# A change to a kernel

A Trainium2 kernel in raw Bass. Each change is traced through the code before it is run; then its result is given, and at the end why.

## The inputs

From the reference program:

~~~python
kernel_name = 'mk_conv_preact_d4_conv_nchw64_r2_c9aec5'
~~~

The reference program's inputs, by name, type and shape:

~~~text
x: float32 [4, 32, 96, 96]
L0_conv_w_qkv: float32 [96, 32]
L0_conv_rel_h: float32 [1, 14, 1, 4]
L0_conv_rel_w: float32 [1, 1, 14, 4]
L1_conv_W_ih: float32 [512, 32]
L1_conv_W_hh: float32 [512, 128]
L1_conv_b_ih: float32 [512]
L1_conv_b_hh: float32 [512]
L1_conv_W_lin: float32 [32, 128]
L1_conv_b_lin: float32 [32]
L2_conv_p_w: float32 [18, 32, 3, 3]
L2_conv_p_b: float32 [18]
L2_conv_m_w: float32 [9, 32, 3, 3]
L2_conv_m_b: float32 [9]
L2_conv_conv_w: float32 [32, 32, 3, 3]
L3_conv_M: float32 [8, 8]
~~~

## The kernel

This version passes the check below. Parts that the changes do not touch are left out, as marked.

~~~python
import itertools
from contextlib import ExitStack
import concourse.bass as bass
from concourse import mybir
F32 = mybir.dt.float32
BF16 = mybir.dt.bfloat16
I32 = mybir.dt.int32
U32 = mybir.dt.uint32
ALU = mybir.AluOpType
ACT = mybir.ActivationFunctionType
AX = mybir.AxisListType
P = 128
B, C, H, W = 4, 32, 96, 96
J = 4
R = H // J
HALO = 3
XR = R + 2 * HALO
GN_EPS = 1e-5
BLOCK = 8
WIN = BLOCK + 2 * HALO
HEADS = 4
D = C // HEADS
NB = 6
KEYS = WIN * WIN
HKEYS = KEYS // 2
HWIN = WIN // 2
QS = BLOCK * BLOCK
SCOLS = NB * BLOCK + 2 * HALO
NTERM = 6
ROWS = NTERM * 2 * D
NT = R // BLOCK
NG = 2 * NT
NU = NG * J
KR = 4
SLOTS = (3, 2, 2, 2)
# ... lines 36 to 39 left out
HID = 128
CHUNKS = ((0, 8), (8, 24), (24, 48), (48, 96))
CHUNK = max(b - a for a, b in CHUNKS)
LIN = 8
# ... lines 44 to 46 left out
HIST = 16
NTAP = 9
PADW = W + 2
NOFF = 2 * NTAP
NOUT = NOFF + NTAP
BLK = 32
NCOL = W // BLK
TROWS = R + 2
NROWS = TROWS + 1
# ... lines 56 to 58 left out
OFFSET_ROWS = ((4, 8, 8, 4), (8, 8, 8), (8, 8, 8), (8, 8, 8))
CHUNK_OF = [(p, sum(rows[:m]), rows[m]) for p, rows in enumerate(OFFSET_ROWS) for m in range(len(rows))]
CHUNKS_UPTO = [sum(len(rows) for rows in OFFSET_ROWS[:p]) for p in range(B + 1)]
UNITS = R * NCOL
UNIT_AT = [(n, u) for n, (_, _, rows) in enumerate(CHUNK_OF) for u in range(rows * NCOL)]
GUNITS = NCOL
NGRP = UNITS // GUNITS
GN = GUNITS * BLK
ADDS = 2
NADD = NGRP // ADDS
SLOTS2 = 4
RING = 6
# ... lines 71 to 77 stand in the diff
NPAIR = W // PAIR
FIRST = 4
HALVES = ((0, FIRST), (FIRST, NPAIR))
USES = ((("q", 0), ("o", 0), ("o", 1)), (("k", 0), ("k", 1)), (("v", 0), ("v", 1)), (("v", 2),))
# ... lines 82 to 84 left out
    kind, i = USES[b][s]
    of = {"q": G + 2, "k": G + 2, "v": G + 1, "o": G - 1}[kind]
# ... lines 87 to 105 left out
MISC = misc_order()
# ... lines 107 to 116 left out
    due, done = [], 0
    for n, upto in stages:
        due += [PARTS * done + PARTS * (upto - done) * (i + 1) // n for i in range(n)]
        done = upto
    return due
def first_point(due, units):
    return next(i for i, n in enumerate(due) if n >= PARTS * units)
def convolution_points(due):
    convolve_at, add_at = [], []
    for k in range(B * NGRP):
        at = first_point(due, GUNITS * (k + 1)) + 2
        if k % ADDS == 0 and k:
            at = max(at, add_at[-1] + 1)
        convolve_at.append(at)
        if k % ADDS == ADDS - 1:
            add_at.append(at + 2)
    return convolve_at, add_at
# ... lines 134 to 181 stand in the diff
    w_q, w_k, w_v, rel, head_mask, head_rows, ones_rows = l0
    w_ih, w_hh, b_ih, b_hh, w_lin, b_lin = l1
# ... lines 184 to 189 stand in the diff
    ctx = ExitStack()
    with ctx:
        def sb(name, shape, dt=F32, where=ctx):
            return where.enter_context(nc.sbuf_tensor(name, shape, dt))
        def sem(name):
            return ctx.enter_context(nc.semaphore(name))
        x = sb("x", [P, B, XR, W])
        ident = sb("ident", [P, P])
# ... lines 198 to 204 left out
        wa = sb("wa", [P, 4 * HID], BF16)
        wb = sb("wb", [P, 4 * HID], BF16)
        bw = sb("bw", [P, 4 * HID], BF16)
        blin = sb("blin", [P, 1])
        wout = sb("wout", [P, NTAP, J * C])
        obias = sb("obias", [P, 1])
# ... lines 211 to 216 stand in the diff
        var = sb("var", [P, 1])
        std = sb("std", [P, 1])
# ... lines 219 to 255 left out
            sig = sb("sig", [HID, 3, W], where=a1)
            gc = sb("gc", [HID, 2, W], where=a1)
            prod = sb("prod", [HID, 2, W], where=a1)
            tcell = sb("tcell", [HID, W], where=a1)
            hist = sb("hist", [HID, HIST, W], where=a1)
            ones = sb("ones", [96, 2 * W], BF16, where=a1)
            whh = sb("whh", [HID, 4 * HID], where=a1)
            wlin = sb("wlin", [HID, C], where=a1)
        with ExitStack() as a2:
            near = sb("near", [P, NROWS, PADW + 1], where=a2)
# ... lines 266 to 276 left out
            mask = sb("mask", [P, CH, NTAP], where=a2)
            mx0 = sb("mx0", [P, CH, NTAP], where=a2)
            mx1 = sb("mx1", [P, CH, NTAP], where=a2)
# ... lines 280 to 295 stand in the diff
        bank = [bank0[:, :]] + [gates_all[:, 512 * i:512 * (i + 1)] for i in range(4)] + [b[:, :] for b in last]
        out_ps = [bank[0][:, ADDS * GN * i:ADDS * GN * (i + 1)] for i in range(2)]
        mean_ps = bank[0][:, 2 * ADDS * GN:2 * ADDS * GN + 1]
# ... lines 299 to 304 left out
        gate = [bank[1 + n][:, 0:2 * W] for n in range(4)]
        warm_ps = bank[7][:, 0:2 * W]
        weight_ps = bank[5][:, 0:GUNITS * NTAP * 4]
        sum_ps = bank[5][:, GUNITS * NTAP * 4:GUNITS * NTAP * 4 + NTAP * C].rearrange("p (n c) -> p n c", c=C)
        lin_ps = [bank[5 if p == 0 else 7][:, 0:LIN * R] for p in range(B)]
        turn_ps = bank[1:5]
# ... lines 311 to 318 stand in the diff
        later_in = sem("later_in")
# ... lines 320 to 377 left out
        if_act = sem("if_act")
# ... lines 379 to 381 left out
        o_act = sem("o_act")
# ... lines 383 to 395 left out
        tab_stored = sem("tab_stored")
        off_done = sem("off_done")
        off_out = sem("off_out")
        raw_done = sem("raw_done")
        mask_done = sem("mask_done")
        chain = sem("chain")
# ... lines 402 to 407 left out
        samp_turned = sem("samp_turned")
        convolved = sem("convolved")
        rows_added = sem("rows_added")
        dense_consts_in = sem("dense_consts_in")
# ... lines 412 to 420 stand in the diff
        dense_read = sem("dense_read")
        dense_summed = sem("dense_summed")
# ... lines 423 to 428 left out
        MATH = 21
# ... lines 430 to 432 left out
        def wait(eng, s, value):
            if value > 0:
                eng.wait_ge(s, value)
        def windows_of(strip_rows):
            (part, parts), (row, rows), (col, _) = strip_rows.ap
# ... lines 438 to 443 stand in the diff
            def load_x(p):
                for i in range(3):
                    rows = slice((0, 11, 19)[i], (11, 19, XR)[i])
                    sp.dma_start(x[:, p, rows, :], x_in[p, :, rows, :]).then_inc(x_loaded[p][i], 16)
# ... lines 448 to 505 left out
            def sequence_parts(p):
# ... lines 507 to 509 left out
                for k, (first, last) in enumerate(CHUNKS):
                    n = len(CHUNKS) * p + k
                    sp.wait_ge(part_ready, n + 1)
                    sp.dma_start(x_parts[:, :, first:last, :], part[:, :, 0:last - first, :]).then_inc(parts_out, 16)
                    sp.wait_ge(parts_out, 16 * (n + 1))
# ... lines 515 to 520 stand in the diff
                sp.dma_start(x[C:P, p, HALO - 1, :], x[0:P - C, p, HALO + R - 1, :]).then_inc(halo_in, 16)
                sp.dma_start(x[0:P - C, p, HALO + R, :], x[C:P, p, HALO, :]).then_inc(halo_in, 16)
                sp.dma_start(cw[:, :, :].rearrange("p t o -> p (t o)"), conv_w).then_inc(taps_in, 16)
                sp.dma_start(base[:, :, :].rearrange("p u n -> p (u n)"), pix_base).then_inc(base_in, 16)
                rows_of = tables[p].rearrange("(s j r) k -> s j r k", s=PADW, j=J)
                for a, b, copies in TSTORES:
# ... lines 527 to 540 stand in the diff
                    sp.dma_start(out[p, :, BS * r:BS * (r + 1), :], image(p)[:, BS * r:BS * (r + 1), :]).then_inc(out_stored, 16)
            load_x(0)
            for dst, src in ((trows[:, :], tile_rows), (ccols[:, :], cell_cols)):
                sp.dma_start(dst, src).then_inc(dense_consts_in, 16)
# ... lines 545 to 549 left out
            for p in range(B):
                attention(p)
                sequence_parts(p)
                if p == 0:
# ... lines 554 to 560 stand in the diff
        @block.gpsimd
        def _(pool):
            n = 0
            def then(ins):
                nonlocal n
                ins.then_inc(pool_step, 1)
                n += 1
                pool.wait_ge(pool_step, n)
# ... lines 569 to 626 left out
        def _(act):
# ... lines 628 to 742 left out
            def lstm(p):
                def cast_part(k, i):
# ... lines 745 to 750 left out
                    act.activation(part[:, i, 0:T], xn[:, 0:T], ACT.Copy).then_inc(part_cast, 1)
                normalise()
                if p == 0:
                    act.wait_ge(later_in, 16 * 4)
# ... lines 755 to 760 stand in the diff
                    if p == 0:
                        act.wait_ge(f_done, tt + 1)
                        act.activation(sig[:, 0, :], gate[0][:, h:h + W], ACT.Sigmoid).then_inc(f_act, 1)
                        act.wait_ge(g_done, tt + 1)
                        act.activation(gc[:, 0, :], gate[1][:, h:h + W], ACT.Tanh).then_inc(g_act, 1)
                        act.wait_ge(i_done, tt + 1)
                        act.activation(sig[:, 1, :], gate[2][:, late:late + W], ACT.Sigmoid).then_inc(i_act, 1)
                        act.wait_ge(o_done, tt + 1)
# ... lines 769 to 785 stand in the diff
                                   bias=shift[:, p % 2, 2:3], scale=rstd[:, p % 2, 2:3]).then_inc(near_ready, 1)
                def copy_rows(i):
                    rows = TURNS[i]
                    act.wait_ge(tab_turned, len(TURNS) * p + i + 1)
                    act.activation(tab[:, :, rows[0]:rows[-1] + 1, :].rearrange("p j r k -> p r j k"),
                                   turn_ps[i % 4][0:PADW, 0:2 * P * len(rows)].rearrange("p (r j k) -> p r j k", j=J, k=2 * C),
                                   ACT.Copy).then_inc(tab_copied, 1)
# ... lines 793 to 810 left out
                for i in range(EARLY):
# ... lines 812 to 823 stand in the diff
                    wait(act, row_turned, n - 1)
                    rows = x[:, p, HALO + BS * r:HALO + BS * (r + 1), :].rearrange("p h (c w) -> p c h w", w=PAIR)
                    act.activation(xr[:, r % 2].rearrange("p c (h w) -> p c h w", w=PAIR), rows, ACT.Identity,
                                   bias=shift[:, p % 2, 3:4], scale=rstd[:, p % 2, 3:4]).then_inc(row_normed, 1)
                def evacuate(r):
                    n = NT * p + r
                    act.wait_ge(row_turned, n + 1)
                    wait(act, row_multiplied, n - 1)
                    for i, (a, b) in enumerate(HALVES):
                        act.activation(xt[:, r % 2, a:b, :], t_ps[i][:, 0:P * (b - a)].rearrange("p (c n) -> p c n", n=P),
# ... lines 834 to 880 stand in the diff
            gn_count = 0
# ... lines 882 to 907 left out
            def record(p, kind, k, pixels):
                nonlocal records_made
                to = conv_stats[:, p, 6 * k:6 * k + 6] if kind == 3 else stats[:, p % 2, kind, 6 * k:6 * k + 6]
# ... lines 911 to 922 stand in the diff
                    ins.then_inc(dense_chain, 1)
                    k += 1
                    dve.wait_ge(dense_chain, k)
                if d == 0:
                    dve.wait_ge(dense_consts_in, 32)
                then(dve.tensor_scalar(cell[:, :, :], left, float(CELL + 1), None, ALU.is_ge))
                for a in range(2, CELLS):
                    then(dve.scalar_tensor_tensor(out=cell[:, :, :], in0=left, scalar=float(CELL * a + 1), in1=cell[:, :, :],
# ... lines 931 to 939 stand in the diff
                then(dve.scalar_tensor_tensor(out=hat, in0=hat, scalar=-1.0, in1=hat, op0=ALU.mult, op1=ALU.max))
                then(dve.tensor_scalar(hat, hat, -1.0, 1.0, ALU.mult, ALU.add))
                then(dve.scalar_tensor_tensor(out=hat, in0=hat, scalar=0.0, in1=mask[:, here, :].rearrange("p u n -> p (u n)").unsqueeze(2).to_broadcast(
# ... lines 943 to 957 stand in the diff
                g = ORDINAL[uu]
                slot, (chunk, at) = g % RING, UNIT_AT[uu]
                if uu % GUNITS == 0:
                    wait(dve, weighted, 2 * g)
# ... lines 962 to 971 left out
            def add_corners(uu):
# ... lines 973 to 977 left out
                dve.tensor_tensor(sum_ps, sum_ps, got[:, slot, :, 2 * C:3 * C], ALU.add).then_inc(corners_added, 1)
                dve.wait_ge(corners_added, 2 * g + 1)
                dve.tensor_tensor(sum_ps, sum_ps, got[:, slot, :, C:2 * C], ALU.add).then_inc(corners_added, 1)
            def turn(uu):
# ... lines 982 to 988 stand in the diff
                    wait(dve, samp_turned, uu)
                    dve.tensor_tensor(samp[:, :, :], sum_ps, got[:, g % RING, :, 0:C], ALU.add).then_inc(reduced, 1)
                    dve.wait_ge(reduced, g + 1)
                    of = samp[:, :, :]
# ... lines 993 to 995 left out
            def add_rows(n):
                p, k = n // NADD, n % NADD
                dve.wait_ge(convolved, ADDS * (n + 1))
                rows = image(p)[:, ADDS * k:ADDS * (k + 1), :].rearrange("p h w -> p (h w)")
                dve.tensor_tensor(rows, out_ps[n % 2], rows, ALU.add).then_inc(rows_added, 1)
                dve.wait_ge(rows_added, n + 1)
                record(p, 3, k, rows)
            def point():
# ... lines 1004 to 1011 stand in the diff
                        weigh(parts_done // PARTS)
# ... lines 1013 to 1023 left out
            def attention(p):
# ... lines 1025 to 1085 left out
                def add_attention(G, i):
# ... lines 1087 to 1097 left out
                    if G % 2 == 1 and i == 1:
                        dve.wait_ge(x_added, n + 1)
                        for k in range(2):
                            half = top + BLOCK // 2 * k
                            record(p, 1, 2 * (G // 2) + k, image(p)[:, half:half + BLOCK // 2, :].rearrange("p h w -> p (h w)"))
# ... lines 1103 to 1108 stand in the diff
                    dve.wait_ge(x_loaded[p][i // 2], 16)
                    record(p, 0, i, image(p)[:, 4 * i:4 * i + 4, :].rearrange("p h w -> p (h w)"))
# ... lines 1111 to 1180 left out
                        load_strip(G + 3)
# ... lines 1182 to 1187 stand in the diff
                    if k >= 1:
                        dve.wait_ge(parts_out, 16 * n)
                    dve.tensor_scalar(xn[:, 0:last - first], image(p).rearrange("p f t -> p t f")[:, first:last, :],
                                      mean[:, p % 2, 1:2], rstd[:, p % 2, 1:2], ALU.subtract, ALU.mult).then_inc(y_ready, 1)
# ... lines 1192 to 1219 left out
                for t in range(W):
# ... lines 1221 to 1239 left out
                    for k, at in ((2, 1), (3, 9)):
                        if t == at:
                            columns(k)
                        if t == at + 2:
# ... lines 1244 to 1250 stand in the diff
                dve.tensor_scalar(x[0:C, p, HALO - 1, :], x[0:C, p, HALO - 1, :], 0.0, mean[0:C, p % 2, 2:3],
                                  ALU.mult, ALU.add).then_inc(near_pads, 1)
                dve.tensor_scalar(x[P - C:P, p, HALO + R:HALO + R + 2, :], x[P - C:P, p, HALO + R:HALO + R + 2, :], 0.0,
# ... lines 1254 to 1263 left out
            def pixel_math(n):
# ... lines 1265 to 1267 left out
                def then(ins):
                    nonlocal k
                    ins.then_inc(chain, 1)
                    k += 1
                    dve.wait_ge(chain, k)
# ... lines 1273 to 1298 left out
                for q, (mxq, fy) in enumerate(((mx0, rest), (mx0, frac), (mx1, rest), (mx1, frac))):
                    dve.tensor_tensor(weight[:, n % SLOTS2, 0:N, :, q], mxq[:, 0:N, :], fy[:, 0:N, NTAP:NOFF], ALU.mult).then_inc(chain, 1)
# ... lines 1301 to 1308 stand in the diff
            def transform(p):
                def add(r):
# ... lines 1311 to 1334 left out
        @block.tensor
        def _(pe):
# ... lines 1337 to 1343 stand in the diff
                pe.wait_ge(gn_aggr, i + 1)
                pe.matmul(mean_ps, quart[:, :], mv[:, 0:1], start=True, stop=True).then_inc(gn_mean, 1)
# ... lines 1346 to 1348 left out
            def convolve(k):
                n = k // ADDS
                pe.wait_ge(samp_turned, GUNITS * (k + 1))
                if k % ADDS == 0:
                    wait(pe, rows_added, n)
                at = GN * (k % ADDS)
# ... lines 1355 to 1390 stand in the diff
                point_count += 1
                while fills_done < FILL_AT[i]:
# ... lines 1393 to 1549 left out
            def lstm(p):
                def both_inputs(first):
# ... lines 1552 to 1554 left out
                    wait(pe, o_act, W * p + first)
# ... lines 1556 to 1571 stand in the diff
                def inputs(first, last, gates):
                    for k, (begin, _) in enumerate(CHUNKS):
# ... lines 1574 to 1611 left out
                if p == 0:
                    pe.wait_ge(weights_ready, 1)
# ... lines 1614 to 1619 stand in the diff
                else:
                    both_inputs(0)
                for t in range(W):
# ... lines 1623 to 1633 left out
                    if t % LIN == 0 and t > 0:
# ... lines 1635 to 1641 stand in the diff
                def turn(i):
# ... lines 1643 to 1650 left out
                def offsets(n):
# ... lines 1652 to 1655 left out
                    for half in range(2):
                        wait(pe, off_out, 2 * (n - 1) + half + 1)
                        for tap in range(NTAP):
                            top = first + rows // 2 * half + tap // 3
                            mm = pe.matmul(off_ps[half][:, 0:rows // 2 * W], cw[:, tap, :],
                                           near[:, top:top + rows // 2, tap % 3:tap % 3 + W], start=(tap == 0), stop=(tap == NTAP - 1))
# ... lines 1662 to 1679 stand in the diff
                    pe.wait_ge(row_normed, n + 1)
                    wait(pe, turned_out, 2 * n)
# ... lines 1682 to 1685 left out
                def multiply(r):
# ... lines 1687 to 1689 left out
                    for c in range(NPAIR):
                        i = c // FIRST
                        mm = pe.matmul(o_ps[i][:, P * (c - FIRST * i):P * (c - FIRST * i + 1)], xt[:, r % 2, c, :], kron[:, :],
# ... lines 1693 to 1699 stand in the diff
                        turn(r + 1)
# ... lines 1701 to 1707 left out
            for p in range(B):
# ... lines 1709 to 1715 stand in the diff
            transform(2)
            points(REST[1])
# ... lines 1718 to 1728 left out
        return nc.dram_tensor(name, array.shape, mybir.dt.from_np(array.dtype), kind="ExternalInput").ap()
# ... lines 1730 to 1754 left out
        rows = np.zeros((96, 4 * HID), np.float32)
        rows[0] = rows[32] = rows[64] = b
# ... lines 1757 to 1762 left out
    bias = np.zeros((J, BLK), np.float32)
# ... lines 1764 to 1785 left out
~~~

## The check

Each version is built for the chip and then run in the instruction-level simulator with its race detector on. The run must end, and the outputs must be finite and agree with the reference within bounds. A version can fail by a data race, a semaphore race, a deadlock, NaN or inf, wrong values, a read of memory that it has not written, or a refusal by the build. The simulator fills memory that was never written with NaN and refuses most reads of bytes that still belong to an earlier tile.

## Change 1, to the kernel above

~~~diff
--- before.py
+++ after.py
@@ -71,7 +71,7 @@
 TURNS = [(r, r + 1) for r in range(1, R + 2, 2)] + [(0,)]
 NEAR_ROWS = ((0, 9), (9, 17), (17, NROWS))
 NEAR_FOR = [next(n + 1 for n, (_, b) in enumerate(NEAR_ROWS) if max(rows) < b) for rows in TURNS]
-EARLY = 4
+EARLY = 8
 TSTORES = ((1, 9, 4), (9, 17, 8), (17, 25, 12), (25, 27, 13), (0, 1, 14))
 BS = 8
 PAIR = 2 * BS
@@ -134,48 +134,63 @@
 PARTS = 3
 TABLE_POINTS = 4
 FLUSH = 8
-ATTENDED = (0, 28, 95, 167)
+ATTENDED = (0, 28, 96, 167)
 STEPPED = (0, 59, 127, 199)
-PREPARED = (0, 66, 138, 210)
+PREPARED = (0, 68, 138, 210)
 SHARED = (213, 216, 230)
 REST = (10, 58 + FLUSH)
 DUE = due_parts()
 CONVOLVE_AT, ADD_AT = convolution_points(DUE)
 LAST = B - 1
-DENSE_GROUPS = (8, 15, 22)
-DENSE = {UNITS * LAST + GUNITS * k + i: GUNITS * d + i for d, k in enumerate(DENSE_GROUPS) for i in range(GUNITS)}
+DENSE_GROUPS = tuple((p, 20) for p in range(LAST)) + ((LAST, 8), (LAST, 15), (LAST, 22))
+DENSE = {UNITS * p + GUNITS * k + i: GUNITS * d + i for d, (p, k) in enumerate(DENSE_GROUPS) for i in range(GUNITS)}
+DENSE_UNIT = {v: uu for uu, v in DENSE.items()}
 GATHERED = [uu for uu in range(B * UNITS) if uu not in DENSE]
 ORDINAL = {uu: g for g, uu in enumerate(GATHERED)}
 DUNITS = len(DENSE)
+GSTEPS = GUNITS * NTAP
+LSTEPS = GSTEPS * LAST
 DSTEPS = DUNITS * NTAP
 CELLS = 4
 CELL = W // CELLS
 FINE = CELL + 1
 KTILES = H // 32
-FINES = ((0, 13), (13, FINE))
+HALF = C // 2 * FINE
+PIECES = 2 * KTILES
 TAPS3 = NTAP // 3
+HATS = 3
+SPREADS = 2
+SAMPLES = 2 * GUNITS
+LATER_HATS = sum(p == LAST for p, _ in DENSE_GROUPS) - 1
+LOCATIONS = GUNITS * NTAP * CELLS
 FAR = 1000.0
-def band_rows(t):
-    at = 32 * t
-    while at < 32 * (t + 1):
-        j = at // R
-        upto = min(R * (j + 1), 32 * (t + 1))
-        yield at - 32 * t, upto - 32 * t, j, at - R * j + 1
-        at = upto
+FIRST_PIECE = 14
+FIRST_HAT = 8
+def pieces_upto(t):
+    n = t - FIRST_PIECE + 1
+    return min(max(4 * (n // 2) + 3 * (n % 2), 0), PIECES * GSTEPS)
+def step_points():
+    sums = []
+    for s in range(GSTEPS):
+        half = [next(t for t in range(W) if pieces_upto(t) >= PIECES * s + KTILES * (h + 1)) for h in range(2)]
+        sums += [half[0] + 1, half[1] + 1, half[1] + 2]
+    hats = [FIRST_HAT + NTAP * n + i for n in range(3 * GUNITS) for i in range(2 * KTILES)]
+    return sums, hats
+SUM_AT, HAT_AT = step_points()
 def dense_points(due):
     resting = len(due) - REST[1] - (NT + 1) - REST[0]
     points = [*range(resting, resting + REST[0]), *range(resting + REST[0] + NT + 1, len(due))]
-    steps, done, last = [0] * len(due), 0, -1
-    for k in DENSE_GROUPS:
+    steps, done, last = [LSTEPS] * len(due), LSTEPS, -1
+    for k in (k for p, k in DENSE_GROUPS if p == LAST):
         usable = [i for i in points if i > last and due[i - 1] < PARTS * (UNITS * LAST + GUNITS * k + 1)]
         for m, i in enumerate(usable):
-            steps[i] = done + GUNITS * NTAP * (m + 1) // len(usable)
-        done += GUNITS * NTAP
+            steps[i] = done + GSTEPS * (m + 1) // len(usable)
+        done += GSTEPS
         last = usable[-1]
     for i in range(1, len(due)):
         steps[i] = max(steps[i], steps[i - 1])
     held = steps[resting + REST[0] - 1]
-    ahead = [min(n + 2, held if i < resting + REST[0] + NT + 1 else DSTEPS) if n else 0 for i, n in enumerate(steps)]
+    ahead = [min(n + 2, held if i < resting + REST[0] + NT + 1 else DSTEPS) if n > LSTEPS else LSTEPS for i, n in enumerate(steps)]
     return steps, ahead, held
 DENSE_AT, FILL_AT, DENSE_HELD = dense_points(DUE)
 def network(nc, x_in, l0, l1, l2, l3, out):
@@ -184,6 +199,8 @@
     conv_w, out_bias, pix_base, out_w, identity, quarter, tile_rows, cell_cols = l2
     m_left, m_right, same_block = l3
     tables = [nc.dram_tensor(f"sample_table{p}", [TABLE, 2 * C], F32, kind="Internal").ap() for p in range(B)]
+    planes = [nc.dram_tensor(f"planes{p}", [C, H, PADW + 1], F32, kind="Internal").ap() for p in range(B)]
+    locations = [nc.dram_tensor(f"locations{d}", [LOCATIONS, P], F32, kind="Internal").ap() for d in range(len(DENSE_GROUPS))]
     k_parts = nc.dram_tensor("k_parts", [2, P, NTERM, NB * KEYS], BF16, kind="Internal").ap()
     q_parts = nc.dram_tensor("q_parts", [2, P, NTERM, NB * 2 * QS], BF16, kind="Internal").ap()
     x_parts = nc.dram_tensor("x_parts", [P, 3, W, R], BF16, kind="Internal").ap()
@@ -211,6 +228,8 @@
         kron = sb("kron", [P, P])
         trows = sb("trows", [P, KTILES])
         ccols = sb("ccols", [P, FINE])
+        first_hat = sb("first_hat", [P, GUNITS, NTAP, FINE])
+        located = sb("located", [LOCATIONS, 1 + LATER_HATS, P])
         eps = sb("eps", [P, 1])
         mv = sb("mv", [P, 2])
         dev = sb("dev", [P, 1])
@@ -280,16 +299,19 @@
             cell = sb("cell", [P, GUNITS, NTAP], where=a2)
             other = sb("other", [P, GUNITS, NTAP], where=a2)
             inner = sb("inner", [P, GUNITS, NTAP], where=a2)
-            cell_rows = sb("cell_rows", [P, DUNITS, NTAP, CELLS], where=a2)
-            col_hat = sb("col_hat", [P, DUNITS, NTAP, FINE], where=a2)
+            cell_rows = sb("cell_rows", [P, 1 + LATER_HATS, GUNITS, NTAP, CELLS], where=a2)
         with ExitStack() as a3:
             xr = sb("xr", [P, 2, NPAIR, P], where=a3)
             xt = sb("xt", [P, 2, NPAIR, P], where=a3)
-            cells = sb("cells", [P, KTILES, FINE, C], where=a3)
-            row_hat = sb("row_hat", [P, 2, KTILES, NTAP, P], where=a3)
-            spanned = sb("spanned", [P, FINE, C], where=a3)
-            broad = sb("broad", [P, 2, TAPS3 * CELLS, 32], where=a3)
-            dsamp = sb("dsamp", [P, DUNITS, NTAP, C], where=a3)
+        with ExitStack() as a4:
+            sb("steps_below", [P, 10440], where=a4)
+            cells = sb("cells", [P, KTILES, C, FINE], where=a4)
+            row_hat = sb("row_hat", [P, HATS, KTILES, TAPS3, P], where=a4)
+            sb("maths_below", [P, 929], where=a4)
+            spread = sb("spread", [P, SPREADS, NTAP, P], where=a4)
+            spanned = sb("spanned", [P, C, FINE], where=a4)
+            dsamp = sb("dsamp", [P, SAMPLES, NTAP, C], where=a4)
+            later_hat = sb("later_hat", [P, LATER_HATS, GUNITS, NTAP, FINE], where=a4)
         bank0 = ctx.enter_context(nc.psum_tensor("bank0", [P, 512], F32))
         gates_all = ctx.enter_context(nc.psum_tensor("gates", [P, 2048], F32))
         last = [ctx.enter_context(nc.psum_tensor(f"bank{i}", [P, 512], F32)) for i in range(5, 8)]
@@ -311,8 +333,11 @@
         off_ps = bank[6:8]
         t_ps = bank[1:3]
         o_ps = bank[3:5]
+        both_gate = [bank[1][:, 0:2 * W], bank[2][:, 0:2 * W], bank[2][:, 2 * W:4 * W], bank[3][:, 0:2 * W]]
+        both_if = bank[2][:, 0:4 * W].rearrange("p (g m) -> p g m", g=2)
         dense_ps = (bank[1:3], bank[3:5])
-        spread_ps = bank[6:8]
+        step_dense_ps = (bank[4], bank[6])
+        located_ps = [b[0:LOCATIONS, 0:P] for b in bank[1:4]]
         x_loaded = [[sem(f"x_loaded{p}{i}") for i in range(3)] for p in range(B)]
         quart_in = sem("quart_in")
         consts_in = sem("consts_in")
@@ -412,9 +437,11 @@
         cells_in = sem("cells_in")
         dense_chain = sem("dense_chain")
         dense_ready = sem("dense_ready")
-        rows_broad = sem("rows_broad")
-        rows_spread = sem("rows_spread")
-        spread_read = sem("spread_read")
+        plane_stored = sem("plane_stored")
+        rows_turned = sem("rows_turned")
+        rows_copied = sem("rows_copied")
+        rows_stored = sem("rows_stored")
+        spread_in = [sem(f"spread_in{i}") for i in range(SPREADS)]
         hat_begun = sem("hat_begun")
         hat_ready = sem("hat_ready")
         dense_filled = sem("dense_filled")
@@ -438,6 +465,13 @@
             return bass.AP(strip_rows.tensor, strip_rows.offset, [[part, parts], [BLOCK * col, NB], [row, rows], [col, WIN]])
         def image(p):
             return x[:, p, HALO:HALO + R, :]
+        def hats_of(d):
+            late = d - LAST
+            return first_hat if late <= 0 else later_hat[:, late - 1]
+        def sums_of(s, h):
+            return (step_dense_ps[h] if s < LSTEPS else dense_ps[s % 2][h])[:, 0:HALF]
+        def groups_of(p):
+            return [d for d, (of, _) in enumerate(DENSE_GROUPS) if of == p]
         block = ctx.enter_context(nc.Block())
         @block.sync
         def _(sp):
@@ -515,6 +549,8 @@
                     for row, piece in enumerate((0, 1, 2, 0)):
                         sp.dma_start(xs[C * row:C * (row + 1), :, first:last, :].rearrange("c j t f -> c j (t f)"),
                                      x_parts[:, piece, first:last, :].rearrange("(j c) t f -> c j (t f)", j=J)).then_inc(xs_in[k], 16)
+                    if k == 1 and p > 0:
+                        load_cells(p - 1)
             def prepare(p):
                 sp.wait_ge(lin_added, W // LIN * (p + 1))
                 wait(sp, tab_stored, 16 * len(TSTORES) * p)
@@ -527,14 +563,18 @@
                     sp.wait_ge(tab_copied, len(TURNS) * p + copies)
                     sp.dma_start(rows_of[:, :, a:b, :].rearrange("s j r k -> s j (r k)"),
                                  tab[:, :, a:b, :].rearrange("s j r k -> s j (r k)")).then_inc(tab_stored, 16)
-            def load_cells():
-                sp.wait_ge(tab_stored, 16 * len(TSTORES) * B)
-                pixels = tables[LAST].rearrange("(s j r) k -> j r s k", s=PADW, j=J)
+                sp.dma_start(planes[p].rearrange("c (j r) s -> j c (r s)", j=J), near[:, 1:1 + R, :].rearrange("p r s -> p (r s)")).then_inc(
+                    plane_stored, 16)
+                for i, d in enumerate(groups_of(p)):
+                    sp.wait_ge(rows_copied, d + 1)
+                    sp.dma_start(locations[d], located[:, i, :]).then_inc(rows_stored, 16)
+            def load_cells(p):
+                sp.wait_ge(plane_stored, 16 * (p + 1))
                 for t in range(KTILES):
                     for a in range(CELLS):
-                        for first, last, j, r in band_rows(t):
-                            sp.dma_start(cells[32 * a + first:32 * a + last, t],
-                                         pixels[j, r:r + last - first, CELL * a + 1:CELL * a + 1 + FINE, 0:C]).then_inc(cells_in, 16)
+                        sp.dma_start(cells[32 * a:32 * (a + 1), t],
+                                     planes[p][:, 32 * t:32 * (t + 1), CELL * a + 1:CELL * a + 1 + FINE].rearrange("c y f -> y c f")).then_inc(
+                                         cells_in, 16)
             def store_rows(p):
                 for r in range(NT):
                     sp.wait_ge(row_added, 2 * (NT * p + r + 1))
@@ -554,7 +594,7 @@
                     for later in range(1, B):
                         load_x(later)
                 prepare(p)
-            load_cells()
+            load_cells(LAST)
             for p in range(B):
                 store_rows(p)
             sp.wait_ge(out_stored, 16 * NT * B)
@@ -755,6 +795,10 @@
                 for k in range(2):
                     for i in range(2):
                         cast_part(k, i)
+                hats_done = 0
+                if p > 0:
+                    for v in range(GUNITS * (p - 1), GUNITS * (p - 1) + SPREADS):
+                        load_spread(v)
                 for t in range(W):
                     tt = W * p + t
                     h, late = W * (t % 2), W * ((t + 1) % 2)
@@ -769,17 +813,20 @@
                         act.activation(sig[:, 2, :], gate[3][:, late:late + W], ACT.Sigmoid).then_inc(o_act, 1)
                     else:
                         act.wait_ge(g_done, tt + 1)
-                        act.activation(gc[:, 0, :], gate[0][:, h:h + W], ACT.Tanh)
+                        act.activation(gc[:, 0, :], both_gate[0][:, h:h + W], ACT.Tanh)
                         act.wait_ge(if_done, tt - W + 1)
-                        act.activation(sig[:, 0:2, :], gates_all[:, 512:1536].rearrange("p (g m) -> p g m", g=2)[:, :, h:h + W],
-                                       ACT.Sigmoid).then_inc(if_act, 1)
+                        act.activation(sig[:, 0:2, :], both_if[:, :, h:h + W], ACT.Sigmoid).then_inc(if_act, 1)
                         act.wait_ge(o_done, tt + 1)
-                        act.activation(sig[:, 2, :], gate[3][:, h:h + W], ACT.Sigmoid).then_inc(o_act, 1)
+                        act.activation(sig[:, 2, :], both_gate[3][:, h:h + W], ACT.Sigmoid).then_inc(o_act, 1)
                     act.wait_ge(cell_done, tt + 1)
                     act.activation(tcell[:, :], gc[:, 1, :], ACT.Tanh).then_inc(tanh_done, 1)
                     for k, at in ((2, 2), (3, 10)):
                         if t in (at, at + 2):
                             cast_part(k, (t - at) // 2)
+                    while p > 0 and hats_done < len(HAT_AT) and HAT_AT[hats_done] <= t:
+                        n, i = hats_done // (2 * KTILES), hats_done % (2 * KTILES)
+                        row_hat_part(3 * GUNITS * (p - 1) + n, i, GUNITS * p)
+                        hats_done += 1
             def prepare(p):
                 def near_rows(a, b):
                     act.activation(near[:, a:b, 1:1 + W], x[:, p, HALO - 1 + a:HALO - 1 + b, :], ACT.Identity,
@@ -812,12 +859,16 @@
                     copy_rows(i)
                 offsets(CHUNKS_UPTO[p])
                 for i in range(EARLY, len(TURNS)):
-                    if i == 9:
+                    copy_rows(i)
+                    if i == 11:
                         masks(CHUNKS_UPTO[p])
-                    copy_rows(i)
                 for n in range(CHUNKS_UPTO[p] + 1, CHUNKS_UPTO[p + 1]):
                     offsets(n)
                     masks(n)
+                for i, d in enumerate(groups_of(p)):
+                    act.wait_ge(rows_turned, d + 1)
+                    wait(act, rows_stored, 16 * d if i == 0 else 0)
+                    act.activation(located[:, i, :], located_ps[i], ACT.Copy).then_inc(rows_copied, 1)
             def transform(p):
                 def normed(r):
                     n = NT * p + r
@@ -834,47 +885,54 @@
                                        ACT.Copy).then_inc(turned_out, 1)
                 normalise()
                 act.wait_ge(tab_stored, 16 * len(TSTORES) * B)
+                act.wait_ge(plane_stored, 16 * B)
                 for r in range(NT):
                     normed(r)
                 for r in range(NT):
                     evacuate(r)
-            def broaden(n):
+            def load_spread(v):
+                d, u = v // GUNITS, v % GUNITS
+                act.wait_ge(rows_stored, 16 * (groups_of(DENSE_GROUPS[d][0])[-1] + 1))
+                wait(act, hat_begun, 3 * KTILES * (v - SPREADS + 1))
+                rows = locations[d].rearrange("(u n a) s -> u a n s", u=GUNITS, a=CELLS)
+                for a in range(CELLS):
+                    act.dma_start(spread[32 * a:32 * (a + 1), v % SPREADS], rows[u, a].unsqueeze(0).to_broadcast([32, NTAP, P])).then_inc(
+                        spread_in[v % SPREADS], 16)
+            def row_hat_part(n, i, units):
                 v, h = n // 3, n % 3
-                if v % GUNITS == 0 and h == 0:
-                    act.wait_ge(dense_ready, v // GUNITS + 1)
-                wait(act, rows_spread, n - 1)
-                act.activation(broad[:, n % 2], cell_rows[:, v, TAPS3 * h:TAPS3 * (h + 1), :].rearrange("p n a -> p (n a)").unsqueeze(2).to_broadcast(
-                    [P, TAPS3 * CELLS, 32]), ACT.Copy).then_inc(rows_broad, 1)
-            def row_hats(v):
-                wait(act, dense_filled, NTAP * (v - 1))
-                for h in range(3):
-                    n = 3 * v + h
-                    if n == 0:
-                        broaden(0)
-                    if n + 1 < 3 * DUNITS:
-                        broaden(n + 1)
-                    act.wait_ge(rows_spread, n + 1)
-                    to = [row_hat[:, v % 2, t, TAPS3 * h:TAPS3 * (h + 1), :].rearrange("p n s -> p (n s)") for t in range(KTILES)]
-                    for t in range(KTILES):
-                        ins = act.activation(to[t], spread_ps[n % 2][:, 0:TAPS3 * P], ACT.Abs, bias=trows[:, t:t + 1]).then_inc(hat_begun, 1)
-                    act.wait_ge(hat_begun, KTILES * (n + 1))
-                    act.sem_inc(spread_read, 1)
-                    for t in range(KTILES):
-                        act.activation(to[t], to[t], ACT.Relu, bias=ccols[:, 0:1], scale=-1.0).then_inc(hat_ready, 1)
+                t = i % KTILES
+                to = row_hat[:, n % HATS, t].rearrange("p n s -> p (n s)")
+                if i == 0:
+                    act.wait_ge(spread_in[v % SPREADS], 16 * CELLS * (v // SPREADS + 1))
+                    wait(act, dense_filled, 2 * TAPS3 * (n - HATS + 1))
+                if i < KTILES:
+                    of = spread[:, v % SPREADS, TAPS3 * h:TAPS3 * (h + 1), :].rearrange("p n s -> p (n s)")
+                    act.activation(to, of, ACT.Abs, bias=trows[:, t:t + 1]).then_inc(hat_begun, 1)
+                    return
+                act.wait_ge(hat_begun, KTILES * n + t + 1)
+                act.activation(to, to, ACT.Relu, bias=ccols[:, 0:1], scale=-1.0).then_inc(hat_ready, 1)
+                if (h, i) == (2, 2 * KTILES - 1) and v + SPREADS < units:
+                    load_spread(v + SPREADS)
+            def row_hats(n):
+                for i in range(2 * KTILES):
+                    row_hat_part(n, i, DUNITS)
             for p in range(B):
                 attention(p)
                 lstm(p)
                 prepare(p)
-            act.wait_ge(tab_stored, 16 * len(TSTORES) * B)
-            act.wait_ge(chain, MATH * len(CHUNK_OF))
-            act.wait_ge(dense_consts_in, 32)
-            row_hats(0)
+            begin = GUNITS * LAST
+            for later in range(begin, begin + SPREADS):
+                load_spread(later)
+            for n in range(3 * begin, 3 * begin + HATS):
+                row_hats(n)
             transform(0)
             transform(1)
-            row_hats(1)
+            held = 3 * begin - (LSTEPS - DENSE_HELD) // TAPS3
+            for n in range(3 * begin + HATS, held):
+                row_hats(n)
             transform(2)
-            for later in range(2, DUNITS):
-                row_hats(later)
+            for n in range(held, 3 * DUNITS):
+                row_hats(n)
             transform(3)
         @block.vector
         def _(dve):
@@ -911,12 +969,12 @@
                 dve.bn_stats(to, pixels).then_inc(stats_done, 1)
                 records_made += 1
             def dense_positions(d):
-                u = GUNITS * DENSE_GROUPS[d]
-                n = next(n for n, (p, first, rows) in enumerate(CHUNK_OF) if p == LAST and NCOL * first <= u < NCOL * (first + rows))
+                of, u = DENSE_GROUPS[d][0], GUNITS * DENSE_GROUPS[d][1]
+                n = next(n for n, (p, first, rows) in enumerate(CHUNK_OF) if p == of and NCOL * first <= u < NCOL * (first + rows))
                 here = slice(u - NCOL * CHUNK_OF[n][1], u - NCOL * CHUNK_OF[n][1] + GUNITS)
                 py, px = pos[:, here, 0:NTAP], pos[:, here, NTAP:NOFF]
                 left = flo[:, here, NTAP:NOFF]
-                units = slice(GUNITS * d, GUNITS * (d + 1))
+                i = d - groups_of(of)[0]
                 k = 16 * d
                 def then(ins):
                     nonlocal k
@@ -931,9 +989,9 @@
                                                   op0=ALU.is_ge, op1=ALU.add))
                 for a in range(CELLS):
                     then(dve.tensor_scalar(other[:, :, :], cell[:, :, :], float(a), FAR, ALU.not_equal, ALU.mult))
-                    then(dve.tensor_tensor(cell_rows[:, units, :, a], other[:, :, :], py, ALU.add))
+                    then(dve.tensor_tensor(cell_rows[:, i, :, :, a], other[:, :, :], py, ALU.add))
                 then(dve.scalar_tensor_tensor(out=inner[:, :, :], in0=cell[:, :, :], scalar=float(-CELL), in1=px, op0=ALU.mult, op1=ALU.add))
-                hat = col_hat[:, units].rearrange("p u n f -> p (u n) f")
+                hat = hats_of(d).rearrange("p u n f -> p (u n) f")
                 then(dve.tensor_tensor(hat, ccols[:, :].unsqueeze(1).to_broadcast([P, GUNITS * NTAP, FINE]),
                                        inner[:, :, :].rearrange("p u n -> p (u n)").unsqueeze(2).to_broadcast([P, GUNITS * NTAP, FINE]),
                                        ALU.subtract))
@@ -943,15 +1001,19 @@
                     [P, GUNITS * NTAP, FINE]), op0=ALU.max, op1=ALU.mult))
                 assert k == 16 * (d + 1)
                 dve.sem_inc(dense_ready, 1)
-            def dense_sum(s):
+            def dense_sum(s, h):
                 v, n = s // NTAP, s % NTAP
-                dve.wait_ge(dense_filled, s + 1)
-                wait(dve, dense_summed, s)
-                for h, (a, b) in enumerate(FINES):
-                    dve.tensor_tensor(spanned[:, a:b, :], dense_ps[s % 2][h][:, 0:C * (b - a)].rearrange("p (f c) -> p f c", c=C),
-                                      col_hat[:, v, n, a:b].unsqueeze(2).to_broadcast([P, b - a, C]), ALU.mult).then_inc(dense_read, 1)
+                d, u = v // GUNITS, v % GUNITS
+                if h < 2:
+                    dve.wait_ge(dense_filled, 2 * s + h + 1)
+                    wait(dve, dense_summed, s)
+                    dve.tensor_tensor(spanned[:, C // 2 * h:C // 2 * (h + 1), :], sums_of(s, h).rearrange("p (c f) -> p c f", f=FINE),
+                                      hats_of(d)[:, u, n, :].unsqueeze(1).to_broadcast([P, C // 2, FINE]), ALU.mult).then_inc(dense_read, 1)
+                    return
                 dve.wait_ge(dense_read, 2 * s + 2)
-                dve.tensor_reduce(dsamp[:, v, n, :], spanned[:, :, :].rearrange("p f c -> p c f"), AX.X, ALU.add).then_inc(dense_summed, 1)
+                if n == 0 and v >= SAMPLES:
+                    dve.wait_ge(samp_turned, DENSE_UNIT[v - SAMPLES] + 1)
+                dve.tensor_reduce(dsamp[:, v % SAMPLES, n, :], spanned[:, :, :], AX.X, ALU.add).then_inc(dense_summed, 1)
             def weigh(uu):
                 if uu in DENSE:
                     return
@@ -982,7 +1044,7 @@
                 k, i = uu // GUNITS, uu % GUNITS
                 if uu in DENSE:
                     dve.wait_ge(dense_summed, NTAP * (DENSE[uu] + 1))
-                    of = dsamp[:, DENSE[uu]]
+                    of = dsamp[:, DENSE[uu] % SAMPLES]
                 else:
                     g = ORDINAL[uu]
                     dve.wait_ge(corners_added, 2 * g + 2)
@@ -1004,8 +1066,8 @@
                 nonlocal point_count, parts_done, adds_done, dense_done
                 i = point_count
                 point_count += 1
-                while dense_done < DENSE_AT[i]:
-                    dense_sum(dense_done)
+                while 3 * LSTEPS <= dense_done < 3 * DENSE_AT[i]:
+                    dense_sum(dense_done // 3, dense_done % 3)
                     dense_done += 1
                 while parts_done < DUE[i]:
                     if parts_done % PARTS == 0:
@@ -1103,6 +1165,7 @@
                 if p == 0:
                     dve.memset(pv_ps[:, :], 0.0).then_inc(pv_zero, 1)
                 wait(dve, tab_stored, 16 * len(TSTORES) * p)
+                wait(dve, plane_stored, 16 * p)
                 dve.memset(strip[:, 0, :, 0:HALO], 0.0).then_inc(edges_zero, 1)
                 dve.memset(strip[:, 1, :, SCOLS - HALO:SCOLS], 0.0).then_inc(edges_zero, 1)
                 for i in range(6):
@@ -1182,6 +1245,7 @@
                 for i in range(2):
                     add_attention(NG - 1, i)
             def lstm(p):
+                nonlocal dense_done
                 def columns(k):
                     first, last = CHUNKS[k]
                     n = len(CHUNKS) * p + k
@@ -1244,7 +1308,13 @@
                             rest_part(k)
                         if t == at + 4:
                             last_part(k)
+                    while p > 0 and dense_done < 3 * GSTEPS * p and SUM_AT[dense_done - 3 * GSTEPS * (p - 1)] <= t:
+                        dense_sum(dense_done // 3, dense_done % 3)
+                        dense_done += 1
                     point()
+                while dense_done < 3 * GSTEPS * p:
+                    dense_sum(dense_done // 3, dense_done % 3)
+                    dense_done += 1
                 add_linear(W // LIN - 1)
             def prepare(p):
                 combine(p, 2, 6)
@@ -1301,8 +1371,8 @@
                     k += 1
                 dve.wait_ge(index_ready, n + 1)
                 dve.sem_inc(chain, (n + 1) * MATH - k - 1)
-                for d, group in enumerate(DENSE_GROUPS):
-                    if p == LAST and first <= GUNITS * group < first + N:
+                for d in groups_of(p):
+                    if first <= GUNITS * DENSE_GROUPS[d][1] < first + N:
                         dense_positions(d)
                 dve.sem_inc(chain, 1)
                 dve.wait_ge(chain, (n + 1) * MATH)
@@ -1337,7 +1407,7 @@
             gn_count = 0
             point_count = 0
             groups_done = 0
-            fills_done = 0
+            fills_done = LSTEPS
             def combine():
                 nonlocal gn_count
                 i = gn_count
@@ -1355,36 +1425,27 @@
                 for tap in range(NTAP):
                     mm = pe.matmul(out_ps[n % 2][:, at:at + GN], wout[:, tap, :], turned[:, k % 2, tap, :], start=(tap == 0), stop=(tap == NTAP - 1))
                 mm.then_inc(convolved, 1)
-            def spread_rows(v):
-                if v == 0:
-                    pe.wait_ge(off_out, 2 * len(CHUNK_OF))
-                for h in range(3):
-                    spread_third(v, h)
-            def spread_third(v, h):
-                n = 3 * v + h
-                pe.wait_ge(rows_broad, n + 1)
-                wait(pe, spread_read, n - 1)
-                for i in range(TAPS3):
-                    mm = pe.transpose(spread_ps[n % 2][:, P * i:P * (i + 1)],
-                                      broad[:, n % 2, CELLS * i:CELLS * (i + 1), :].rearrange("p a y -> p (a y)"), ident[:, :])
-                mm.then_inc(rows_spread, 1)
+            def dense_piece(s, h, t):
+                v, n = s // NTAP, s % NTAP
+                late = s >= LSTEPS
+                if (h, t) == (0, 0):
+                    if s % GSTEPS == 0:
+                        pe.wait_ge(cells_in, 16 * KTILES * CELLS * min(v // GUNITS + 1, B))
+                    pe.wait_ge(hat_ready, KTILES * (3 * v + n // TAPS3 + 1))
+                if t == 0:
+                    wait(pe, dense_read, 2 * (s - (2 if late and s >= LSTEPS + 2 else 1)) + h + 1)
+                mm = pe.matmul(sums_of(s, h), row_hat[:, 3 * v % HATS + n // TAPS3, t, n % TAPS3, :],
+                               cells[:, t, C // 2 * h:C // 2 * (h + 1), :].rearrange("p c f -> p (c f)"), start=(t == 0), stop=(t == KTILES - 1))
+                if t == KTILES - 1:
+                    mm.then_inc(dense_filled, 1)
             def dense_fill(s):
-                v, n = s // NTAP, s % NTAP
-                if n % 3 == 0 and v + 1 < DUNITS:
-                    spread_third(v + 1, n // 3)
-                if s == 0:
-                    pe.wait_ge(cells_in, 16 * CELLS * sum(1 for t in range(KTILES) for _ in band_rows(t)))
-                if s in (0, DENSE_HELD):
-                    transformed = 2 if s == 0 else 3
+                if s in (LSTEPS, DENSE_HELD):
+                    transformed = 2 if s == LSTEPS else 3
                     pe.wait_ge(turned_out, 2 * NT * transformed)
                     pe.wait_ge(row_added, 2 * NT * transformed)
-                pe.wait_ge(hat_ready, KTILES * (3 * v + n // TAPS3 + 1))
-                wait(pe, dense_read, 2 * (s - 1))
-                for t in range(KTILES):
-                    for h, (a, b) in enumerate(FINES):
-                        mm = pe.matmul(dense_ps[s % 2][h][:, 0:C * (b - a)], row_hat[:, v % 2, t, n, :],
-                                       cells[:, t, a:b, :].rearrange("p f c -> p (f c)"), start=(t == 0), stop=(t == KTILES - 1))
-                mm.then_inc(dense_filled, 1)
+                for h in range(2):
+                    for t in range(KTILES):
+                        dense_piece(s, h, t)
             def point():
                 nonlocal point_count, groups_done, fills_done
                 i = point_count
@@ -1556,16 +1617,16 @@
                     xin = xs[:, :, first:first + 2, :].rearrange("p j t f -> p t j f")
                     for n, g in enumerate(BOTH_GATE_OF):
                         w = slice(HID * g, HID * (g + 1))
-                        pe.matmul(gate[n], wa[:, w], xin, start=True, stop=False, skip_group_check=True)
-                        pe.matmul(gate[n], wb[:, w], xin, start=False, stop=False, skip_group_check=True)
-                        mm = pe.matmul(gate[n], bw[0:96, w], ones[0:96, :], start=False, stop=(first == 0), skip_group_check=True)
+                        pe.matmul(both_gate[n], wa[:, w], xin, start=(n != 2), stop=False, skip_group_check=True)
+                        pe.matmul(both_gate[n], wb[:, w], xin, start=False, stop=False, skip_group_check=True)
+                        mm = pe.matmul(both_gate[n], bw[0:96, w], ones[0:96, :], start=False, stop=(first == 0), skip_group_check=True)
                         if first == 0 and n != 1:
                             mm.then_inc((g_done, None, if_done, o_done)[n], 1)
                 def both_recurrence(t):
                     pe.wait_ge(hid_done, W * p + t)
                     h = W * (t % 2)
                     for n, g in enumerate(BOTH_GATE_OF):
-                        mm = pe.matmul(gate[n][:, h:h + W], whh[:, HID * g:HID * (g + 1)], hist[:, (t - 1) % HIST, :], start=False, stop=True,
+                        mm = pe.matmul(both_gate[n][:, h:h + W], whh[:, HID * g:HID * (g + 1)], hist[:, (t - 1) % HIST, :], start=False, stop=True,
                                        skip_group_check=True)
                         if n != 1:
                             mm.then_inc((g_done, None, if_done, o_done)[n], 1)
@@ -1614,6 +1675,7 @@
                     pe.wait_ge(later_in, 16 * 4)
                 pe.wait_ge(bias_ones, p + 1)
                 pe.wait_ge(steps_in, 32 * (p + 1))
+                pieces_done = 0
                 if p == 0:
                     inputs(0, 2, (0, 1))
                     inputs(0, 1, (2, 3))
@@ -1635,7 +1697,12 @@
                         linear(t // LIN - 1)
                     elif p == 0 and t < W - 1:
                         keep_warm()
+                    while p > 0 and pieces_done < pieces_upto(t):
+                        s, at = GSTEPS * (p - 1) + pieces_done // PIECES, pieces_done % PIECES
+                        dense_piece(s, at // KTILES, at % KTILES)
+                        pieces_done += 1
                     point()
+                assert p == 0 or pieces_done == PIECES * GSTEPS
                 pe.wait_ge(hid_done, W * (p + 1))
                 linear(W // LIN - 1)
             def prepare(p):
@@ -1662,18 +1729,23 @@
                         mm.then_inc(off_done, 1)
                         point()
                 combine()
+                wait(pe, dense_read, 2 * GSTEPS * p)
                 for i in range(EARLY):
                     turn(i)
                 point()
                 offsets(CHUNKS_UPTO[p])
                 for i in range(EARLY, len(TURNS)):
                     turn(i)
-                    if i % 4 == 3:
+                    if i in (9, 11):
                         point()
                 point()
                 for n in range(CHUNKS_UPTO[p] + 1, CHUNKS_UPTO[p + 1]):
                     offsets(n)
                 pe.wait_ge(tab_copied, len(TURNS) * (p + 1))
+                for i, d in enumerate(groups_of(p)):
+                    pe.wait_ge(dense_ready, d + 1)
+                    pe.transpose(located_ps[i], cell_rows[:, i].rearrange("p u n a -> p (u n a)"),
+                                 ident[:, :]).then_inc(rows_turned, 1)
             def transform(p):
                 def turn(r):
                     n = NT * p + r
@@ -1693,7 +1765,8 @@
                                        start=True, stop=True)
                     mm.then_inc(row_multiplied, 1)
                 combine()
-                wait(pe, dense_read, 2 * fills_done)
+                if fills_done > LSTEPS:
+                    pe.wait_ge(dense_read, 2 * fills_done)
                 turn(0)
                 for r in range(NT):
                     if r + 1 < NT:
@@ -1709,7 +1782,6 @@
                 attention(p)
                 lstm(p)
                 prepare(p)
-            spread_rows(0)
             transform(0)
             transform(1)
             points(REST[0])
~~~

### Trace

1. The diff in order.
- `EARLY` 4→8; `ATTENDED` and `PREPARED` move by one or two units.
- `DENSE_GROUPS` gains one group (20) per batch 0 to 2. New step tables `SUM_AT`, `HAT_AT`, `pieces_upto`.
- DRAM `planes` and `locations`; SBUF `first_hat`, `located`, arena `a4` with two pads; `cell_rows` reshaped, `col_hat` and `broad` gone.
- PSUM: `both_gate` in banks 1, 2, 2, 3; `step_dense_ps` in banks 4 and 6; `located_ps` in banks 1 to 3.
- Semaphores `plane_stored`, `rows_turned`, `rows_copied`, `rows_stored`, `spread_in[2]`.
- SP: plane store, location store, `load_cells(p)`. ACT: `load_spread`, `row_hat_part`. DVE: `dense_sum` in thirds. PE: `dense_piece`, the transposes, start flags, and the late read distance of 2.

2. Gates. Does packing two gates in bank 2 lose a sum? `start=(n != 2)`: n=1 starts first and clears the bits of the whole bank. It has finished its own input products before n=2 begins, and n=2 without start overwrites columns 192:384 because their bits are clear. The Trainium skill (PSUM) gives this as the valid idiom for disjoint columns. The recurrence adds with start=False to set bits. ACT reads `both_if` after `if_done`, posted at n=2, the last write to bank 2; n=3 goes to bank 3. Closed.

3. Piece schedule. `pieces_upto(14)`=3, (15)=4, (16)=7, (93)=160, (94)=162 after the cap of 6·27. The assert holds. `HAT_AT` for n=0 is 8..13, n=8 ends at 85. Piece 18 (step 3, needing hat 1) runs at t=22, and hat 1 ends at 22. Could that cycle? PE has already issued recurrence 22; ACT issues the hat after `tanh_done` of 22, so it progresses.

4. Row hat slots. ACT writes n%3 after `dense_filled` ≥ 6(n-2); n=3 needs 6, which is steps 0 to 2 at two increments each. PE reads `3 * v % HATS + n // TAPS3`, which is 0, 1 or 2, the same slot. `hat_ready` gets 3 per n, and PE waits 3(3v+h+1). Each Relu waits for its own Abs through `hat_begun`. Equal.

5. Spread slots. Each v posts 64 on `spread_in[v%2]`, and the wait is 64(v//2+1): v=0, 2, 4 give 64, 128, 192. Load v+2 is issued after v was waited for, and after `hat_begun` 9(v-1)... for v=2 the value is 9, unit 0 complete. At p=2, v=3 waits 18, and v=4 waits 27. At the end v=9 and 10 wait 72 and 81. Increments of different loads never share a count in flight.

6. DVE sums. (s,h) waits `dense_filled` 2s+h+1 and `dense_summed` s; the reduce waits `dense_read` 2s+2. During the steps PE waits 2(s-1)+h+1 before it rewrites bank 4 or 6. Late, s=81 and 82 wait on the previous step and from 83 on s-2, whose bank pair is s%2. Fills run two steps ahead: at a point with n sums the last fill is n+1, needing step n-1, which DVE sums in that point. DVE finishes `SUM_AT` values past 95 (94+2) in the trailing loop. No hang.

7. Sample slots. `dsamp` v%6: v=6 waits for unit 60 turned, long past by `lstm(3)`. v=12 waits for unit 204 (`PREPARED` 210), v=15 for 240, before group 15 ends. Units 60..62, 132..134, 204..206 lie between `STEPPED` (59, 127, 199) and `PREPARED` (68, 138, 210), so they are used after their sums and before the next attention can overlay them.

8. Banks 4 and 6 then serve the table turns and offsets. `wait(pe, dense_read, 2 * GSTEPS * p)` is 54p, every read so far. Closed. In `transform(0)` `fills_done` is 81 and the wait is skipped, but `prepare(3)` waited for 162.

9. Locations. Groups 0..5 give `dense_ready` 1..6. PE transposes [128,108] to [108,128] in banks 1 to 3 after all `tab_copied`; ACT copies after `rows_turned`, with `located` protected by `rows_stored` 16d (48 at d=3). The store order (u n a) matches the load's rearrange. PE's later use of banks 1 to 3 follows `row_normed` in the transform, issued by ACT after its copies; attention's normalisation lines are left out.

10. Does PE hang on `dense_ready`? All of its `prepare` points stand before that wait, and points in the turns stay two (9, 11 instead of 7, 11). `masks` moves behind copy 11, whose turn is issued before the point at 11, so of the points in the turns one precedes it, as before.

11. Planes. Near row 1 is image row 0, and column 1 is image column 0; cells read columns 24a+1 to 24a+25, as the old table load did. Column 98 of `near` goes to DRAM; its writer is left out, but the cells end at column 97. The store views shape [4,32,2376] against [128,2376]; counts agree at 304128, and whether the builder accepts unlike shapes is not shown. Near reuse is held by `plane_stored` in DVE and in ACT's transform.

12. Cells. 12 DMAs, 192 per load; PE waits 192, 384, 576, 768. Each reload follows `rows_copied`, so PE's earlier pieces are complete.

13. Arena. `a4`: cells start at float 10440, spread at 17232, `dsamp` at 20336, `later_hat` at 22064, end 23414. The final ACT hats no longer wait on `tab_stored`. Could `tab` overlap? near takes 27·99=2673, and a table of 4·27·64=6912 gives 9585, under 10440. Listed step buffers give 7552, plus about 2880 for `xn` and `part` if they take their natural sizes, 10432, just under the pad. The maths end is in left-out declarations. `xr` and `xt` take 3072 and lie below. `rows_stored` 96 covers the removed `chain` and `dense_consts_in` waits: DVE waited for the constants at d=0, and group 22 is in the last chunk.

14. Late ACT order. Hats 27..29 come before `transform(0)`, needing `dense_filled` up to 162. Then up to held = ceil(`DENSE_HELD`/3): the last needs 3(held-3) steps, fewer than `DENSE_HELD`, so PE can supply them before `transform(2)`.

15. Weighing: no printed line yields a fault. The riskiest new access is the reuse of `a4` above live step and maths buffers; the pads and the `rows_stored` chain close it as far as printed. The unlike store shapes and unseen declarations leave some doubt. The forecast is a pass.

Verdict before the run: it passes the check (chance of passing: 73 in 100).

### Result

The version passed the check. It also gave the right result on a Trainium2 chip.

## Why change 1 passed

A near version failed with a data race:

~~~text
PsumBankConflict: PSUM bank conflict (core 0): Activation READ(gates) and the earlier PE WRITE(gates) both use PSUM bank 1, partitions 0-31, and nothing orders them: the earlier instruction is PE instruction #13308 and engine Activation is only synchronized with PE instructions through #13307.
Prior Instruction I-45676 :  PE Matmult wait:S[dense_ready]>=5 out=[dt.float32@gates_set+128:[[2048, 108], [1, 128]]] in=[dt.float32@ident_set:[[128, 128], [1, 128]], dt.float32@cell_rows_set+108:[[324, 128], [1, 108]]] start_tensor_calc=True stop_tensor_calc=True is_transpose=True tile_size=(128, 128) tile_position=(0, 0)  update:S[rows_turned]++1
[cut]
~~~

From that version to this one (the hunks that bear on the fault; 3 others are left out):

~~~diff
--- before.py
+++ after.py
@@ -338,5 +338,5 @@
         dense_ps = (bank[1:3], bank[3:5])
         step_dense_ps = (bank[4], bank[6])
-        located_ps = bank[1]
+        located_ps = [b[0:LOCATIONS, 0:P] for b in bank[1:4]]
         x_loaded = [[sem(f"x_loaded{p}{i}") for i in range(3)] for p in range(B)]
         quart_in = sem("quart_in")
@@ -869,5 +869,5 @@
                     act.wait_ge(rows_turned, d + 1)
                     wait(act, rows_stored, 16 * d if i == 0 else 0)
-                    act.activation(located[:, i, :], located_ps[0:LOCATIONS, P * i:P * (i + 1)], ACT.Copy).then_inc(rows_copied, 1)
+                    act.activation(located[:, i, :], located_ps[i], ACT.Copy).then_inc(rows_copied, 1)
             def transform(p):
                 def normed(r):
@@ -1744,5 +1745,5 @@
                 for i, d in enumerate(groups_of(p)):
                     pe.wait_ge(dense_ready, d + 1)
-                    pe.transpose(located_ps[0:LOCATIONS, P * i:P * (i + 1)], cell_rows[:, i].rearrange("p u n a -> p (u n a)"),
+                    pe.transpose(located_ps[i], cell_rows[:, i].rearrange("p u n a -> p (u n a)"),
                                  ident[:, :]).then_inc(rows_turned, 1)
             def transform(p):
~~~

At `LAST` there are three groups, so `prepare(3)` issues three PE transposes. Each waits only `dense_ready` d+1. ACT's copy of group d waits `rows_turned` d+1, and no wait holds the next transpose until that copy has ended. PE may therefore write group d+1 while ACT reads group d.

`located_ps = [b[0:LOCATIONS, 0:P] for b in bank[1:4]]` keeps this right: the three results lie in banks 1, 2 and 3.

The near version had `located_ps = bank[1]` and columns `P * i:P * (i + 1)`. Its message shows the PE write with `S[dense_ready]>=5`, out at `gates_set+128` and `cell_rows_set+108`, which is d=4, i=1. ACT was synchronized only through #13307. The ACT read is not printed as an instruction; it is likely the d=3 copy, which waits `rows_turned` 4. The columns were disjoint, yet the bank was shared.

The deciding rule is that two engines may not access one PSUM bank and quadrant unordered, whatever the columns. The message applies it, and the Trainium skill (PSUM) states it and describes a hardware error. The near version on a chip: not run. Batches 0 to 2 have one group each, so this pair cannot arise there.

The trace in hindsight. Step 9 came nearest to deciding it: it placed the transposes "in banks 1 to 3" and paired the copies with `rows_turned`. It never asked whether the transpose of d=4 could meet the copy of d=3, so the real risk was passed by without an argument. Steps 2, 4, 5, 6 and 12 recount correctly.

The pass settles step 11's doubt about the unlike store shapes, since the build took them. It also bears out step 13's arena in the simulator; that sum used undeclared sizes of `xn`, `part` and `xs`. Step 10 rested on left-out waits in the table turn, and step 9 left the normalisation lines open.

To carry over. When several PE results are each copied out by another engine and nothing orders a later result against an earlier copy, check that each result has its own PSUM bank or quadrant; disjoint columns of one bank and quadrant do not suffice.
